# Two graph attention layers with gating, residuals and layer normalisation

A Trainium2 kernel in Tile, and a series of changes to it. Each change is traced through the code, then its result is given.

Phase A computes the first layer and the second layer's value projection over 32 pairs of 128-row tiles, and phase B the rest of the second over 16 quads. Each 768-wide projection in `by_token` or `by_feature` is done as seven block products, in the order of `TURNS`, on sums and differences of 384-wide blocks. `Beat` fixes the issue order: `product` emits matmuls, then one `tick()` runs the previous product's read, then the work in `soon`, then one step of each generator line whose count is 0. Attention runs as such lines beside the products, with ScalarE doing tanh and exponentials, VectorE and GpSimd the arithmetic, and phase A's PSUM shared by the `dense` tiles, `turn` and `f_ps`. Semaphores follow from tracked reads and writes in the order the code traces them, and the `held` flags keep two tiles from using the first 768 columns of `turn`, or `f_ps`, together.

## The inputs

The reference program's inputs, by name, type and shape:

~~~text
x: float32 [128, 64, 768]
adj: bool [128, 64, 64]
L0_gnn_W: float32 [12, 768, 64]
L0_gnn_b: float32 [64]
L0_gnn_w_src: float32 [12, 64, 1]
L0_gnn_w_dst: float32 [12, 64, 1]
L0_gnn_H_w: float32 [768, 768]
L0_gnn_H_b: float32 [768]
L1_gnn_Wq: float32 [768, 768]
L1_gnn_bq: float32 [768]
L1_gnn_Wk: float32 [768, 768]
L1_gnn_bk: float32 [768]
L1_gnn_Wv: float32 [768, 768]
L1_gnn_bv: float32 [768]
L1_gnn_Wf: float32 [768, 768]
L1_gnn_bf: float32 [768]
~~~

## The kernel

This version passes the check below.

~~~python
import math
from contextlib import ExitStack
import concourse.bass as bass
import concourse.tile as tile
from concourse import mybir
from concourse._compat import with_exitstack
from concourse.masks import make_identity
F32 = mybir.dt.float32
U8 = mybir.dt.uint8
AF = mybir.ActivationFunctionType
ALU = mybir.AluOpType
AX = mybir.AxisListType
PSUM = bass.MemoryType.PSUM
DRAM = bass.MemoryType.DRAM
P = 128
N = 64
D = 768
KC = D // P
KH = KC // 2
HALF = D // 2
H0, E0 = 12, 64
H1, E1 = 6, 128
BANK = 512
EP = E0 + 2
LEAKY = 0.2
EPS = 1e-5
NEG = -float(2**60)
X11, X12, X21, X22, S1, S2, S3, S4 = range(8)
W11, W21, W22, T1, T2, T3, N4 = range(7)
PLACES = {X11: 0, X12: 1, X22: 2, S1: 3, S2: 4, S3: 5, S4: 6}
TURNS = (
    ("P1", 0, X11, W11),
    ("P6", 1, S2, T2),
    ("P5", 2, S1, T1),
    ("P2", 0, X12, W21),
    ("P7", 1, S3, T3),
    ("P3", 2, S4, W22),
    ("P4", 1, X22, N4),
)
class Beat:
    def __init__(self):
        self.lines = []
        self.soon = []
        self.due = None
    def start(self, line, after=0):
        self.lines.append([after, line])
    def product(self, emit, then):
        emit()
        self.tick()
        self.due = then
    def tick(self):
        due, self.due = self.due, None
        soon, self.soon = self.soon, []
        if due:
            due()
        for work in soon:
            work()
        for line in list(self.lines):
            if line[0] > 0:
                line[0] -= 1
                continue
            wait = next(line[1], None)
            if wait is None:
                self.lines.remove(line)
            else:
                line[0] = wait - 1
    def until(self, there):
        while not there():
            self.tick()
    def drain(self):
        while self.due or self.soon or self.lines:
            self.tick()
@with_exitstack
def two_layers(
    ctx: ExitStack,
    tc: tile.TileContext,
    x: bass.AP,
    xT: bass.AP,
    adj: bass.AP,
    w0: bass.AP,
    b0: bass.AP,
    w_src: bass.AP,
    w_dst: bass.AP,
    h_w: bass.AP,
    h_b: bass.AP,
    wq: bass.AP,
    bq: bass.AP,
    wk: bass.AP,
    bk: bass.AP,
    wv: bass.AP,
    bv: bass.AP,
    wf: bass.AP,
    bf: bass.AP,
    out: bass.AP,
):
    nc = tc.nc
    n_tiles = x.shape[0] // P
    n_quads = n_tiles // 4
    n_pairs = n_tiles // 2
    beat = Beat()
    const = ctx.enter_context(tc.tile_pool(name="const", bufs=1))
    wpool = ctx.enter_context(tc.tile_pool(name="weights", bufs=3))
    dram = ctx.enter_context(tc.tile_pool(name="dram", bufs=1, space=DRAM))
    dense = ctx.enter_context(tc.tile_pool(name="dense", bufs=4, space=PSUM))
    tiny = ctx.enter_context(tc.tile_pool(name="tiny", bufs=3))
    def sb(pool, shape, tag, name, bufs=None, dtype=F32):
        return pool.tile(shape, dtype, tag=tag, name=name, bufs=bufs)
    ident = const.tile([P, P], F32, name="ident")
    make_identity(nc, ident)
    power = const.tile([P, 1], F32, name="power")
    nc.vector.memset(power, -0.5)
    three = const.tile([P, 1], F32, name="three")
    nc.vector.memset(three, 3.0)
    bv_sb = const.tile([P, KC], F32, name="bv_sb")
    bq_sb = const.tile([P, H1], F32, name="bq_sb")
    bk_sb = const.tile([P, H1], F32, name="bk_sb")
    def prepared(w, name, queue, engine):
        t = sb(wpool, [P, 7, KH, HALF], "w", name)
        blocks = w.rearrange("(k c p) (m n) -> k m p c n", k=2, p=P, m=2)
        for at, k, m in ((W11, 0, 0), (W21, 1, 0), (W22, 1, 1), (T3, 0, 1)):
            queue.dma_start(t[:, at], blocks[k, m])
        yield t
        engine.tensor_tensor(t[:, T1], t[:, T3], t[:, W11], ALU.subtract)
        yield 1
        engine.tensor_tensor(t[:, T2], t[:, W22], t[:, T1], ALU.subtract)
        yield 1
        engine.tensor_tensor(t[:, T3], t[:, W22], t[:, T3], ALU.subtract)
        engine.tensor_tensor(t[:, N4], t[:, W21], t[:, T2], ALU.subtract)
    def at_once(steps):
        t = next(steps)
        for _ in steps:
            pass
        return t
    def heads(ap, n):
        return ap.rearrange("p (h e) -> p h e", h=n)
    def over_heads(ap, n):
        return ap.unsqueeze(1).to_broadcast([P, n, ap.shape[1]])
    def per_head(ap, k):
        return ap.unsqueeze(2).to_broadcast([P, ap.shape[1], k])
    def row(w, name, pool):
        t = pool.tile([P, w.shape[0]], F32, name=name)
        nc.sync.dma_start(t, w.partition_broadcast(P))
        return t
    def sums_of_tokens(engine, s, b11, b12, b21, b22):
        engine.tensor_tensor(s[:, 0], b21, b22, ALU.add)
        engine.tensor_tensor(s[:, 1], s[:, 0], b11, ALU.subtract)
        yield 1
        engine.tensor_tensor(s[:, 2], b11, b21, ALU.subtract)
        engine.tensor_tensor(s[:, 3], b12, s[:, 1], ALU.subtract)
    def by_token(name, blocks, w, reads):
        sums = [sb(dense, [P, BANK], "dense", f"{name}{i}") for i in range(3)]
        begun = set()
        for what, to, xb, wb in TURNS:
            ps = sums[to][:, 0:HALF]
            def emit():
                for c in range(KH):
                    nc.tensor.matmul(
                        ps,
                        lhsT=blocks[xb][:, c, :],
                        rhs=w[:, wb, c, :],
                        start=(c == 0 and to not in begun),
                        stop=(c == KH - 1),
                        skip_group_check=True,
                    )
            read = reads[what]
            beat.product(emit, lambda read=read, ps=ps: read(ps))
            begun.add(to)
    def variance_to_scale(y, eps, name):
        stats = tiny.tile([P, 2, nc.vector.BN_STATS_DIM], F32, tag="stats", name=f"st_{name}")
        for i in range(2):
            nc.vector.bn_stats(stats[:, i, :], y[:, i * HALF : (i + 1) * HALF])
        mv = tiny.tile([P, nc.vector.BN_AGGR_DIM], F32, tag="mv", name=f"mv_{name}")
        nc.vector.bn_aggr(mv, stats.rearrange("p a b -> p (a b)"))
        rs = tiny.tile([P, 2], F32, tag="rs", name=f"rs_{name}")
        nc.vector.tensor_scalar(rs[:, 0:1], mv[:, 1:2], eps, None, ALU.add)
        nc.vector.tensor_scalar(rs[:, 1:2], mv[:, 0:1], -1.0, None, ALU.mult)
        yield rs
        nc.gpsimd.tensor_tensor(rs[:, 0:1], rs[:, 0:1], power, ALU.pow)
        nc.gpsimd.tensor_tensor(rs[:, 1:2], rs[:, 1:2], rs[:, 0:1], ALU.mult)
    x1_there = [dram.tile([P, D], F32, name=f"x1_there_{t}") for t in range(n_tiles)]
    v_there = [dram.tile([P, D], F32, name=f"v_there_{t}") for t in range(n_tiles)]
    ops_there = [dram.tile([P, 2, 7 * KH, P], F32, name=f"ops_there_{q}") for q in range(n_quads)]
    ready = {}
    def phase_a(pa, ps_a, dst_pool):
        w0_sb = at_once(prepared(w0, "w0_sb", nc.scalar, nc.vector))
        def load_xT(p):
            t = sb(pa, [P, KC, 2, P], "xT", f"xT_{p}", 1)
            nc.sync.dma_start(t, xT[:, p])
            return [t[:, 0:KH, 0], t[:, KH:KC, 0], t[:, 0:KH, 1], t[:, KH:KC, 1]]
        def x_blocks(p):
            b = load_xT(p)
            s = sb(pa, [P, 4, KH, P], "sx", f"sx_{p}", 1)
            yield 3
            yield from sums_of_tokens(nc.gpsimd, s, *b)
            blocks[p] = b + [s[:, i] for i in range(4)]
        blocks = {}
        beat.start(x_blocks(0))
        w_dst_sb = row(w_dst, "w_dst_sb", pa)
        w_src_sb = row(w_src, "w_src_sb", pa)
        b0_sb = row(b0, "b0_sb", pa)
        h_b_sb = row(h_b, "h_b_sb", pa)
        h_w_line = prepared(h_w, "h_w_sb", nc.scalar, nc.vector)
        h_w_sb = next(h_w_line)
        nc.sync.dma_start(bv_sb, bv.rearrange("(c p) -> p c", p=P))
        nc.sync.dma_start(bq_sb, bq.rearrange("(c p) -> p c", p=P))
        nc.sync.dma_start(bk_sb, bk.rearrange("(c p) -> p c", p=P))
        wv_line = prepared(wv, "wv_sb", nc.scalar, nc.vector)
        wv_sb = next(wv_line)
        beat.start(h_w_line, 4)
        beat.start(wv_line, 11)
        def tmp(name):
            return sb(pa, [P, D], "tmp", name, 8)
        def part(name):
            return sb(pa, [P, HALF], "part", name, 8)
        def tiles_of(p):
            return 4 * (p // 2) + p % 2, 4 * (p // 2) + p % 2 + 2
        def hidden(p, A, B):
            for S in (A, B):
                t = S["t"]
                S["h"] = sb(pa, [P, H0, EP], "h", f"h_{t}", 3)
                S["th"] = tmp(f"th_{t}")
                nc.gpsimd.memset(S["h"][:, :, E0 : E0 + 1], 1.0)
            u = {}
            def h_of(S, m):
                return S["h"][:, 6 * m : 6 * m + 6, 0:E0]
            def th_of(S, m):
                return heads(S["th"][:, m * HALF : (m + 1) * HALF], 6)
            def half_done(S, m):
                beat.soon.append(lambda: nc.scalar.activation(th_of(S, m), h_of(S, m), AF.Tanh))
            def p1(ps):
                u[1] = part(f"h1_{p}")
                nc.scalar.copy(u[1], ps)
            def p6(ps):
                u[2] = part(f"h2_{p}")
                nc.vector.tensor_tensor(u[2], u[1], ps, ALU.add)
            def p2(ps):
                nc.scalar.copy(h_of(A, 0), heads(ps, 6))
                nc.scalar.activation(th_of(A, 0), heads(ps, 6), AF.Tanh)
            def p5(ps):
                u[3] = part(f"h3_{p}")
                nc.vector.tensor_tensor(u[3], u[1], ps, ALU.add)
            def p7(ps):
                nc.vector.tensor_tensor(h_of(B, 1), heads(u[3], 6), heads(ps, 6), ALU.add)
                half_done(B, 1)
            def p4(ps):
                nc.vector.tensor_tensor(h_of(B, 0), heads(u[1], 6), heads(ps, 6), ALU.add)
                half_done(B, 0)
                beat.start(attend(B), 2)
            def p3(ps):
                nc.vector.tensor_tensor(h_of(A, 1), heads(u[2], 6), heads(ps, 6), ALU.add)
                half_done(A, 1)
                beat.start(attend(A), 1)
            by_token(f"h_{p}_", blocks[p], w0_sb, dict(P1=p1, P2=p2, P3=p3, P4=p4, P5=p5, P6=p6, P7=p7))
        def gate(p, A, B):
            for S in (A, B):
                t = S["t"]
                S["g"] = sb(pa, [P, D], "gate", f"g_{t}", 2)
                S["x"] = sb(pa, [P, D], "x", f"x_{t}", 2)
                nc.sync.dma_start(S["x"], x[t * P : (t + 1) * P, :])
            u = {}
            def g_of(S, m):
                return S["g"][:, m * HALF : (m + 1) * HALF]
            def done(S):
                g = S["g"]
                def steps():
                    nc.scalar.activation(g, g, AF.Tanh, scale=0.5)
                    yield 1
                    S["xg"] = tmp(f"xg_{S['t']}")
                    nc.scalar.activation(S["xg"], g, AF.Identity, bias=three, scale=-1.0)
                    yield 1
                    nc.gpsimd.tensor_tensor(S["xg"], S["xg"], S["x"], ALU.mult)
                beat.start(steps(), 0)
            def p1(ps):
                u[1] = part(f"g1_{p}")
                nc.vector.tensor_tensor(u[1], h_b_sb[:, HALF:D], ps, ALU.add)
                u[4] = part(f"g4_{p}")
                nc.vector.tensor_tensor(u[4], h_b_sb[:, 0:HALF], ps, ALU.add)
            def p6(ps):
                u[2] = part(f"g2_{p}")
                nc.vector.tensor_tensor(u[2], u[1], ps, ALU.add)
            def p2(ps):
                nc.vector.tensor_tensor(g_of(A, 0), h_b_sb[:, 0:HALF], ps, ALU.add)
            def p5(ps):
                u[3] = part(f"g3_{p}")
                nc.vector.tensor_tensor(u[3], u[1], ps, ALU.add)
            def p7(ps):
                nc.vector.tensor_tensor(g_of(B, 1), u[3], ps, ALU.add)
            def p4(ps):
                nc.vector.tensor_tensor(g_of(B, 0), u[4], ps, ALU.add)
                done(B)
            def p3(ps):
                nc.vector.tensor_tensor(g_of(A, 1), u[2], ps, ALU.add)
                done(A)
            by_token(f"g_{p}_", blocks[p], h_w_sb, dict(P1=p1, P2=p2, P3=p3, P4=p4, P5=p5, P6=p6, P7=p7))
        def value(p):
            A, B = tiles_of(p)
            u = {}
            def kept(t, m, name):
                r = part(name)
                to = v_there[t][:, m * HALF : (m + 1) * HALF]
                beat.soon.append(lambda: nc.sync.dma_start(to, r))
                return r
            def p1(ps):
                u[1] = part(f"v1_{p}")
                nc.scalar.copy(u[1], ps)
            def p6(ps):
                u[2] = part(f"v2_{p}")
                nc.vector.tensor_tensor(u[2], u[1], ps, ALU.add)
            def p2(ps):
                nc.scalar.copy(kept(A, 0, f"v11_{p}"), ps)
            def p5(ps):
                u[3] = part(f"v3_{p}")
                nc.vector.tensor_tensor(u[3], u[1], ps, ALU.add)
            def p7(ps):
                nc.vector.tensor_tensor(kept(B, 1, f"v22_{p}"), u[3], ps, ALU.add)
            def p4(ps):
                nc.vector.tensor_tensor(kept(B, 0, f"v21_{p}"), u[1], ps, ALU.add)
            def p3(ps):
                nc.vector.tensor_tensor(kept(A, 1, f"v12_{p}"), u[2], ps, ALU.add)
            by_token(f"v_{p}_", x1_blocks.pop(p), wv_sb, dict(P1=p1, P2=p2, P3=p3, P4=p4, P5=p5, P6=p6, P7=p7))
        def attend(S):
            t, h, th = S["t"], S["h"], S["th"]
            bias, src, top, up, low = S["aside"]
            bc = tmp(f"bc_{t}")
            nc.gpsimd.tensor_tensor(bc, th, w_dst_sb, ALU.mult)
            yield 1
            dst = tiny.tile([P, H0], F32, tag="dst", name=f"dst_{t}")
            nc.vector.tensor_reduce(dst, heads(bc, H0), AX.X, ALU.add)
            yield 1
            there = sb(dst_pool, [P, H0], "dst", f"there_{t}", 4)
            nc.sync.dma_start(there, dst)
            for b in range(2):
                rows = slice(b * N, (b + 1) * N)
                nc.sync.dma_start(
                    bc[rows, :],
                    there[rows, :].rearrange("j h -> (j h)").partition_broadcast(N),
                )
            nc.gpsimd.tensor_tensor(th, th, w_src_sb, ALU.mult)
            yield 1
            nc.vector.tensor_scalar(bias, S["a8"], 1.0, -NEG, ALU.subtract, ALU.mult)
            yield 1
            nc.vector.tensor_reduce(src, heads(th, H0), AX.X, ALU.add)
            yield 1
            d = tmp(f"d_{t}")
            dh = heads(d, H0)
            nc.vector.tensor_tensor(
                dh, bc.rearrange("p (j h) -> p h j", h=H0), over_heads(bias, H0), ALU.add
            )
            yield 1
            m = tiny.tile([P, 2, H0], F32, tag="m0", name=f"m0_{t}")
            nc.vector.tensor_reduce(m[:, 0], dh, AX.X, ALU.max)
            nc.vector.tensor_tensor(m[:, 1], m[:, 0], src, ALU.add)
            nc.vector.tensor_tensor(top, m[:, 0], src, ALU.add)
            nc.vector.scalar_tensor_tensor(m[:, 1], top, LEAKY, m[:, 1], ALU.mult, ALU.max)
            nc.vector.tensor_tensor(up, src, m[:, 1], ALU.subtract)
            nc.vector.scalar_tensor_tensor(low, src, LEAKY, m[:, 1], ALU.mult, ALU.subtract)
            nc.gpsimd.tensor_tensor(
                h[:, :, 0:E0], h[:, :, 0:E0], over_heads(b0_sb, H0), ALU.add
            )
            yield 1
            e = tmp(f"e_{t}")
            nc.vector.scalar_tensor_tensor(heads(e, H0), dh, LEAKY, per_head(low, N), ALU.mult, ALU.add)
            nc.vector.tensor_tensor(dh, dh, per_head(up, N), ALU.add)
            yield 1
            nc.scalar.activation(e, e, AF.Exp)
            nc.scalar.activation(d, d, AF.Exp)
            hx = sb(pa, [P, 6, EP], "hx", f"hx_{t}", 2)
            hp = h.rearrange("p (c r) e -> p r c e", r=2)
            nc.sync.dma_start(hx[0:N, :, 0 : E0 + 1], hp[N:P, 0, :, 0 : E0 + 1])
            nc.sync.dma_start(hx[N:P, :, 0 : E0 + 1], hp[0:N, 1, :, 0 : E0 + 1])
            yield 1
            nc.vector.tensor_tensor(d, d, e, ALU.max)
            yield 1
            while held["turn"]:
                yield 1
            sT_ps = turn
            held["turn"] = True
            for c in range(KC):
                nc.tensor.transpose(sT_ps[:, c * P : (c + 1) * P], d[:, c * P : (c + 1) * P], ident)
            yield 1
            sT = tmp(f"sT_{t}")
            nc.scalar.copy(sT, sT_ps[:, 0:D])
            held["turn"] = False
            yield 1
            while held["f"]:
                yield 1
            held["f"] = True
            f_ps = sb(ps_a, [P, 2 * BANK], "f", f"f_ps_{t}", 1)
            for hd in range(H0):
                r = hd % 2
                at = r * BANK + hd // 2 * EP
                for b in range(2):
                    rows = slice(r * N, (r + 1) * N)
                    nc.tensor.matmul(
                        f_ps[b * N : (b + 1) * N, at : at + E0 + 1],
                        lhsT=sT[rows, hd // 2 * P + b * N : hd // 2 * P + (b + 1) * N],
                        rhs=(h[rows, hd, 0 : E0 + 1] if r == b else hx[rows, hd // 2, 0 : E0 + 1]),
                        start=True,
                        stop=True,
                    )
                if hd == 5:
                    yield 1
            yield 1
            f_ps = f_ps.rearrange("p (r n) -> p r n", r=2)[:, :, 0 : 6 * EP]
            f_ps = f_ps.rearrange("p r (c e) -> p r c e", c=6)
            r = tiny.tile([P, 2, 6, 1], F32, tag="r0", name=f"r0_{t}")
            nc.vector.reciprocal(r, f_ps[:, :, :, E0 : E0 + 1])
            f = sb(pa, [P, D], "y", f"f_{t}", 3)
            nc.vector.tensor_tensor(
                f.rearrange("p (c r e) -> p r c e", r=2, c=6),
                f_ps[:, :, :, 0:E0],
                r.to_broadcast([P, 2, 6, E0]),
                ALU.mult,
            )
            held["f"] = False
            e = tmp(f"elu_{t}")
            nc.vector.tensor_scalar(e, f, 0.0, None, ALU.min)
            yield 1
            nc.scalar.activation(e, e, AF.Exp)
            yield 1
            nc.vector.scalar_tensor_tensor(f, e, -1.0, f, ALU.add, ALU.max)
            nc.vector.scalar_tensor_tensor(f, S["g"], 1.0, f, ALU.add, ALU.mult)
            nc.vector.tensor_tensor(f, f, S["xg"], ALU.add)
            yield 1
            scale = variance_to_scale(f, 4.0 * EPS, f"0_{t}")
            rs = next(scale)
            yield 1
            next(scale, None)
            yield 1
            nc.scalar.activation(f, f, AF.Identity, bias=rs[:, 1:2], scale=rs[:, 0:1])
            yield 1
            nc.sync.dma_start(x1_there[t], f)
            while held["turn"]:
                yield 1
            x1T_ps = turn
            held["turn"] = True
            for c in range(KC):
                nc.tensor.transpose(x1T_ps[:, c * P : (c + 1) * P], f[:, c * P : (c + 1) * P], ident)
            yield 1
            p, side = S["p"], S["side"]
            if p not in x1_all:
                x1_all[p] = sb(pa, [P, 8, KH, P], "x1b", f"x1b_{p}", 1)
            xo = x1_all[p]
            nc.scalar.copy(
                xo[:, 2 * side : 2 * side + 2].rearrange("p k c t -> p (k c t)"), x1T_ps[:, 0:D]
            )
            held["turn"] = False
            turned[p] = turned.get(p, 0) + 1
            if turned[p] == 2:
                yield 1
                yield from sums_of_tokens(nc.gpsimd, xo[:, S1 : S4 + 1], *[xo[:, i] for i in range(4)])
                x1_blocks[p] = [xo[:, i] for i in range(8)]
                yield 1
                there = ops_there[p // 2][:, p % 2]
                nc.sync.dma_start(there[:, 0 : 2 * KH], xo[:, 0:2].rearrange("p k c t -> p (k c) t"))
                nc.sync.dma_start(there[:, 2 * KH : 7 * KH], xo[:, 3:8].rearrange("p k c t -> p (k c) t"))
        x1_all, x1_blocks, turned = {}, {}, {}
        turn = ps_a.tile([P, 2 * BANK], F32, name="turn")
        held = {"turn": False, "f": False}
        def masks(p, A, B):
            a8 = sb(pa, [P, 2, N], "a8", f"a8_{p}", 2, U8)
            q, i = p // 2, p % 2
            nc.sync.dma_start(a8, adj[:, q, i : i + 3 : 2, :])
            for i, S in enumerate((A, B)):
                at = D + i * P
                parts = [turn[:, at : at + N]]
                parts += [turn[:, at + N + k * H0 : at + N + (k + 1) * H0] for k in range(4)]
                S["aside"], S["a8"] = parts, a8[:, i]
        for p in range(n_pairs):
            ta, tb = tiles_of(p)
            A = {"t": ta, "p": p, "side": 0}
            B = {"t": tb, "p": p, "side": 1}
            masks(p, A, B)
            beat.until(lambda: p in blocks)
            hidden(p, A, B)
            gate(p, A, B)
            blocks.pop(p)
            if p + 1 < n_pairs:
                beat.start(x_blocks(p + 1), 1)
            if p:
                beat.until(lambda: p - 1 in x1_blocks)
                value(p - 1)
        for name, w in (("wq_sb", wq), ("wk_sb", wk)):
            ready[name] = prepared(w, name, nc.scalar, nc.gpsimd)
            ready[name] = next(ready[name]), beat.start(ready[name], 6)
        beat.until(lambda: n_pairs - 1 in x1_blocks)
        value(n_pairs - 1)
        beat.drain()
    with (
        tc.tile_pool(name="pa", bufs=1) as pa,
        tc.tile_pool(name="ps_a", bufs=1, space=PSUM) as ps_a,
        tc.tile_pool(name="dst_there", bufs=1, space=DRAM) as dst_pool,
        tc.manual_schedule(),
    ):
        phase_a(pa, ps_a, dst_pool)
    def phase_b(pb, ps_b):
        wq_sb, wk_sb = ready["wq_sb"][0], ready["wk_sb"][0]
        wf_sb = at_once(prepared(wf, "wf_sb", nc.scalar, nc.gpsimd))
        bf_sb = row(bf, "bf_sb", pb)
        def last_bias():
            for m, parts in enumerate((((0, W11), (1, W21)), ((0, W11), (0, T1), (1, W22)))):
                ps = sb(dense, [P, BANK], "dense", f"bias_ps_{m}")[:, 0:HALF]
                steps = [(k * KH + c, wb, c) for k, wb in parts for c in range(KH)]
                for i, (at, wb, c) in enumerate(steps):
                    nc.tensor.matmul(
                        ps,
                        lhsT=bv_sb[:, at : at + 1].to_broadcast([P, P]),
                        rhs=wf_sb[:, wb, c, :],
                        start=(i == 0),
                        stop=(i == len(steps) - 1),
                    )
                to = bf_sb[:, m * HALF : (m + 1) * HALF]
                nc.vector.tensor_tensor(to, to, ps, ALU.add)
        def part(name):
            return sb(pb, [P, HALF], "part", name, 8)
        def load_block(q, k):
            t = sb(pb, [P, KH, 2, P], f"ops{k}", f"ops_{q}_{k}", 1)
            at = PLACES[k] * KH
            for i in range(2):
                nc.sync.dma_start(t[:, :, i, :], ops_there[q][:, i, at : at + KH, :])
            return t.rearrange("p c i t -> p c (i t)")
        def load(Q):
            q = Q["q"]
            a8 = sb(pb, [P, 4, N], "a8", f"a8b_{q}", 2, U8)
            nc.sync.dma_start(a8, adj[:, q])
            bias = sb(pb, [P, 4, N], "bias", f"biasb_{q}", 2)
            nc.vector.tensor_scalar(bias, a8, 1.0, -NEG, ALU.subtract, ALU.mult)
            Q["bias"] = bias
            Q["v"] = []
            for i in range(4):
                v = sb(pb, [P, 2, HALF], "v", f"v_{q}_{i}", 4)
                there = v_there[4 * q + i].rearrange("(b j) n -> j b n", b=2)
                for r in range(2):
                    nc.sync.dma_start(v[r * N : (r + 1) * N], there[:, :, r * HALF : (r + 1) * HALF])
                Q["v"].append(v)
        def by_feature(name, blocks, w, f, b_sb, r, then=None):
            sums = [sb(dense, [P, BANK], "dense", f"{name}{i}") for i in range(3)]
            begun = set()
            lo, hi = b_sb[:, f : f + 1], b_sb[:, f + 3 : f + 4]
            T = 2 * P
            u = {}
            def more(i, ps):
                u[i] = part(f"{name}u{i}")[:, 0:T]
                nc.vector.tensor_tensor(u[i], u[1], ps, ALU.add)
            def p1(ps):
                u[1] = part(f"{name}u1")[:, 0:T]
                nc.scalar.copy(u[1], ps)
            def p2(ps):
                nc.scalar.activation(r[:, 0, 0:T], ps, AF.Identity, bias=lo)
            def p7(ps):
                nc.vector.scalar_tensor_tensor(r[:, 1, T : 2 * T], ps, hi, u[3], ALU.add, ALU.add)
            def p4(ps):
                nc.vector.scalar_tensor_tensor(r[:, 0, T : 2 * T], ps, lo, u[1], ALU.add, ALU.add)
            def p3(ps):
                nc.vector.scalar_tensor_tensor(r[:, 1, 0:T], ps, hi, u[2], ALU.add, ALU.add)
            reads = dict(P1=p1, P2=p2, P3=p3, P4=p4, P5=lambda ps: more(3, ps), P6=lambda ps: more(2, ps), P7=p7)
            for what, to, xb, wb in TURNS:
                ps = sums[to][:, 0:T]
                def emit():
                    for c in range(KH):
                        nc.tensor.matmul(
                            ps,
                            lhsT=w[:, wb, c, f * P : (f + 1) * P],
                            rhs=blocks[xb][:, c, :],
                            start=(c == 0 and to not in begun),
                            stop=(c == KH - 1),
                            skip_group_check=True,
                        )
                read = reads[what]
                beat.product(emit, lambda read=read, ps=ps: read(ps))
                begun.add(to)
                if then:
                    then(xb)
        def slab(Q, f, qT, kT):
            q = Q["q"]
            s_ps = sb(ps_b, [P, 4, 2, N], "s", f"s_ps_{q}_{f}", 1)
            for r in range(2):
                for i in range(4):
                    for b in range(2):
                        at = slice(i * P + b * N, i * P + (b + 1) * N)
                        nc.tensor.matmul(
                            s_ps[b * N : (b + 1) * N, i, r, :],
                            lhsT=qT[:, r, at],
                            rhs=kT[:, r, at],
                            start=True,
                            stop=True,
                        )
            yield 1
            s = sb(pb, [P, 4, 2, N], "s", f"s_{q}_{f}", 2)
            s3 = s.rearrange("p i r j -> p (i r) j")
            nc.vector.tensor_tensor(
                s, s_ps, Q["bias"].unsqueeze(2).to_broadcast([P, 4, 2, N]), ALU.add
            )
            m = tiny.tile([P, 8], F32, tag="m1", name=f"m1_{q}_{f}")
            nc.vector.tensor_reduce(m, s3, AX.X, ALU.max)
            yield 1
            nc.vector.tensor_tensor(s3, s3, per_head(m, N), ALU.subtract)
            yield 1
            nc.scalar.activation(s, s, AF.Exp, scale=1.0 / math.sqrt(E1))
            yield 1
            d = tiny.tile([P, 8], F32, tag="d1", name=f"d1_{q}_{f}")
            nc.vector.tensor_reduce(d, s3, AX.X, ALU.add)
            rd = tiny.tile([P, 8], F32, tag="r1", name=f"r1_{q}_{f}")
            nc.vector.reciprocal(rd, d)
            yield 1
            nc.vector.tensor_tensor(s3, s3, per_head(rd, N), ALU.mult)
            yield 1
            sT_ps = sb(ps_b, [P, 4, P], "turned", f"sT1_ps_{q}_{f}", 1)
            for i in range(4):
                nc.tensor.transpose(sT_ps[:, i, :], s[:, i].rearrange("p r j -> p (r j)"), ident)
            yield 1
            sT = sb(pb, [P, 4, P], "sT", f"sT1_{q}_{f}", 2)
            nc.scalar.copy(sT, sT_ps)
            yield 1
            c_ps = sb(ps_b, [P, 2, 4, P], "c", f"c_ps_{q}_{f}", 1)
            for i in range(4):
                for r in range(2):
                    rows = slice(r * N, (r + 1) * N)
                    for b in range(2):
                        nc.tensor.matmul(
                            c_ps[:, r, i, b * N : (b + 1) * N],
                            lhsT=Q["v"][i][rows, b, f * E1 : (f + 1) * E1],
                            rhs=sT[rows, i, b * N : (b + 1) * N],
                            start=True,
                            stop=True,
                        )
            yield 1
            if f == 0:
                Q["c"] = [sb(pb, [P, 2, KH, 2, P], "cT", f"cT_{q}_{i}", 3) for i in range(2)]
            for i in range(2):
                to = Q["c"][i][:, :, f]
                src = c_ps.rearrange("p r (k i) t -> p r i k t", i=2)[:, :, i]
                (nc.scalar.copy if i == 0 else nc.vector.tensor_copy)(to, src)
            if f == 2:
                Q["done"] = True
                if q + 1 < n_quads:
                    load(quads[q + 1])
        def operands(Q, i):
            while not Q.get("done"):
                yield 1
            q, c = Q["q"], Q["c"][i]
            s = sb(pb, [P, 4, KH, P], "sc", f"sc_{q}_{i}", 2)
            b = [c[:, 0, :, 0], c[:, 1, :, 0], c[:, 0, :, 1], c[:, 1, :, 1]]
            yield from sums_of_tokens(nc.vector, s, *b)
            Q["ob", i] = b + [s[:, k] for k in range(4)]
        def rows_of(Q, i):
            q = Q["q"]
            for k in range(2):
                t = 4 * q + 2 * k + i
                y = sb(pb, [P, D], "y", f"y_{t}", 4)
                nc.sync.dma_start(y, x1_there[t])
                Q["y", i, k] = y
            yield 2
            for k in range(2):
                y = Q["y", i, k]
                nc.gpsimd.tensor_tensor(y, y, bf_sb, ALU.add)
                yield 1
        def output(Q, i):
            q = Q["q"]
            ya, yb = Q["y", i, 0], Q["y", i, 1]
            lo, hi = slice(0, HALF), slice(HALF, D)
            u = {}
            name = f"o_{q}_{i}_"
            def with_rows(k, of, y, m):
                def work():
                    u[k] = part(f"{name}{k}")
                    nc.gpsimd.tensor_tensor(u[k], u[of], y[:, m], ALU.add)
                beat.soon.append(work)
            def p1(ps):
                u[1] = part(f"{name}1")
                nc.scalar.copy(u[1], ps)
                with_rows(4, 1, yb, lo)
            def p6(ps):
                u[2] = part(f"{name}2")
                nc.vector.tensor_tensor(u[2], u[1], ps, ALU.add)
                with_rows(5, 2, ya, hi)
            def p2(ps):
                nc.vector.tensor_tensor(ya[:, lo], ya[:, lo], ps, ALU.add)
            def p5(ps):
                u[3] = part(f"{name}3")
                nc.vector.tensor_tensor(u[3], u[1], ps, ALU.add)
                with_rows(6, 3, yb, hi)
            def p7(ps):
                nc.vector.tensor_tensor(yb[:, hi], u[6], ps, ALU.add)
            def p4(ps):
                nc.vector.tensor_tensor(yb[:, lo], u[4], ps, ALU.add)
                beat.start(normed(yb, 4 * q + 2 + i), 0)
            def p3(ps):
                nc.vector.tensor_tensor(ya[:, hi], u[5], ps, ALU.add)
                beat.start(normed(ya, 4 * q + i), 0)
            by_token(name, Q["ob", i], wf_sb, dict(P1=p1, P2=p2, P3=p3, P4=p4, P5=p5, P6=p6, P7=p7))
        def normed(y, t):
            scale = variance_to_scale(y, EPS, f"1_{t}")
            rs = next(scale)
            yield 1
            next(scale, None)
            yield 1
            nc.scalar.activation(y, y, AF.Identity, bias=rs[:, 1:2], scale=rs[:, 0:1])
            yield 1
            nc.sync.dma_start(out[t * P : (t + 1) * P, :], y)
        blocks = {xb: load_block(0, xb) for _, _, xb, _ in TURNS}
        quads = {q: {"q": q} for q in range(n_quads)}
        Q, before = quads[0], None
        load(Q)
        last_bias()
        for q in range(n_quads + 1):
            for f in range(3):
                if q < n_quads:
                    qT = sb(pb, [P, 2, 4 * P], "qT", f"qT_{q}_{f}", 1)
                    by_feature(f"q_{q}_{f}_", blocks, wq_sb, f, bq_sb, qT)
                if f < 2 and before:
                    beat.start(operands(before, f))
                    beat.start(rows_of(before, f))
                if q < n_quads:
                    kT = sb(pb, [P, 2, 4 * P], "kT", f"kT_{q}_{f}", 1)
                    then = None
                    if f == 2 and q + 1 < n_quads:
                        then = lambda xb: blocks.update({xb: load_block(q + 1, xb)})
                    by_feature(f"k_{q}_{f}_", blocks, wk_sb, f, bk_sb, kT, then)
                    beat.start(slab(Q, f, qT, kT), 1)
                if f < 2 and before:
                    beat.until(lambda: ("ob", f) in before)
                    output(before, f)
            before, Q = Q, quads.get(q + 1)
        beat.drain()
    with (
        tc.tile_pool(name="pb", bufs=1) as pb,
        tc.tile_pool(name="ps_b", bufs=1, space=PSUM) as ps_b,
        tc.manual_schedule(),
    ):
        phase_b(pb, ps_b)
def kernel(**inputs):
    import numpy as np
    import concourse.bacc as bacc
    from concourse.bass_utils import run_bass_kernel_spmd
    def of(name, shape=None):
        a = np.asarray(inputs[name])
        return a if shape is None else a.reshape(shape)
    tokens = 128 * 64
    quads = tokens // P // 4
    arrays = {
        "x": of("x", (tokens, D)),
        "xT": of("x", (quads, 2, 2, P, KC, P)).transpose(5, 0, 2, 4, 1, 3).reshape(P, 2 * quads, KC, 2, P),
        "adj": of("adj").reshape(quads, 4, P, N).transpose(2, 0, 1, 3),
        "w0": of("L0_gnn_W").transpose(1, 0, 2).reshape(D, D),
        "b0": of("L0_gnn_b"),
        "w_src": of("L0_gnn_w_src", (D,)),
        "w_dst": of("L0_gnn_w_dst", (D,)),
        "h_w": of("L0_gnn_H_w").T,
        "h_b": of("L0_gnn_H_b"),
        "wq": of("L1_gnn_Wq"),
        "bq": of("L1_gnn_bq"),
        "wk": of("L1_gnn_Wk"),
        "bk": of("L1_gnn_bk"),
        "wv": of("L1_gnn_Wv"),
        "bv": of("L1_gnn_bv"),
        "wf": of("L1_gnn_Wf"),
        "bf": of("L1_gnn_bf"),
    }
    arrays = {f"in_{k}": np.ascontiguousarray(v) for k, v in arrays.items()}
    nc = bacc.Bacc("TRN2", target_bir_lowering=False, num_devices=1)
    args = [
        nc.dram_tensor(k, v.shape, mybir.dt.from_np(v.dtype), kind="ExternalInput").ap()
        for k, v in arrays.items()
    ]
    args.append(nc.dram_tensor("out", (tokens, D), F32, kind="ExternalOutput").ap())
    with tile.TileContext(nc) as tc:
        two_layers(tc, *args)
    r = run_bass_kernel_spmd(nc, [arrays], core_ids=[0])
    return r.results[0]["out"].reshape(128, N, D)
~~~

## The check

Each version is built for the chip and then run in the instruction-level simulator with its race detector on. The run must end, and the outputs must be finite and agree with the reference within bounds. A version can fail by a data race (a PSUM bank conflict among them), a semaphore race, a deadlock, NaN or inf, wrong values, a read of memory that it has not written, or a refusal by the build. The simulator fills memory that was never written with NaN and refuses most reads of bytes that still belong to an earlier tile. Tile gives a tile its slot at its first write; tiles of one tag take their slots in the order in which the code first writes them, while other ready work may be reordered; a deadlock over slots is found when the kernel is built.

## Change 1, to the kernel above

~~~diff
--- before.py
+++ after.py
@@ -141,9 +141,10 @@
         t = pool.tile([P, w.shape[0]], F32, name=name)
         nc.sync.dma_start(t, w.partition_broadcast(P))
         return t
-    def sums_of_tokens(engine, s, b11, b12, b21, b22):
-        engine.tensor_tensor(s[:, 0], b21, b22, ALU.add)
-        engine.tensor_tensor(s[:, 1], s[:, 0], b11, ALU.subtract)
+    def sums_of_tokens(engine, s, b11, b12, b21, b22, first=None):
+        first = first or engine
+        first.tensor_tensor(s[:, 0], b21, b22, ALU.add)
+        first.tensor_tensor(s[:, 1], s[:, 0], b11, ALU.subtract)
         yield 1
         engine.tensor_tensor(s[:, 2], b11, b21, ALU.subtract)
         engine.tensor_tensor(s[:, 3], b12, s[:, 1], ALU.subtract)
@@ -245,11 +246,11 @@
             def p4(ps):
                 nc.vector.tensor_tensor(h_of(B, 0), heads(u[1], 6), heads(ps, 6), ALU.add)
                 half_done(B, 0)
-                beat.start(attend(B), 2)
+                beat.start(attend(B), 1)
             def p3(ps):
                 nc.vector.tensor_tensor(h_of(A, 1), heads(u[2], 6), heads(ps, 6), ALU.add)
                 half_done(A, 1)
-                beat.start(attend(A), 1)
+                beat.start(attend(A), 0)
             by_token(f"h_{p}_", blocks[p], w0_sb, dict(P1=p1, P2=p2, P3=p3, P4=p4, P5=p5, P6=p6, P7=p7))
         def gate(p, A, B):
             for S in (A, B):
@@ -320,7 +321,7 @@
             by_token(f"v_{p}_", x1_blocks.pop(p), wv_sb, dict(P1=p1, P2=p2, P3=p3, P4=p4, P5=p5, P6=p6, P7=p7))
         def attend(S):
             t, h, th = S["t"], S["h"], S["th"]
-            bias, src, top, up, low = S["aside"]
+            bias, src, top, low = S["aside"]
             bc = tmp(f"bc_{t}")
             nc.gpsimd.tensor_tensor(bc, th, w_dst_sb, ALU.mult)
             yield 1
@@ -347,12 +348,12 @@
                 dh, bc.rearrange("p (j h) -> p h j", h=H0), over_heads(bias, H0), ALU.add
             )
             yield 1
-            m = tiny.tile([P, 2, H0], F32, tag="m0", name=f"m0_{t}")
+            m = tiny.tile([P, 3, H0], F32, tag="m0", name=f"m0_{t}")
             nc.vector.tensor_reduce(m[:, 0], dh, AX.X, ALU.max)
             nc.vector.tensor_tensor(m[:, 1], m[:, 0], src, ALU.add)
             nc.vector.tensor_tensor(top, m[:, 0], src, ALU.add)
             nc.vector.scalar_tensor_tensor(m[:, 1], top, LEAKY, m[:, 1], ALU.mult, ALU.max)
-            nc.vector.tensor_tensor(up, src, m[:, 1], ALU.subtract)
+            nc.vector.tensor_tensor(m[:, 2], src, m[:, 1], ALU.subtract)
             nc.vector.scalar_tensor_tensor(low, src, LEAKY, m[:, 1], ALU.mult, ALU.subtract)
             nc.gpsimd.tensor_tensor(
                 h[:, :, 0:E0], h[:, :, 0:E0], over_heads(b0_sb, H0), ALU.add
@@ -360,17 +361,22 @@
             yield 1
             e = tmp(f"e_{t}")
             nc.vector.scalar_tensor_tensor(heads(e, H0), dh, LEAKY, per_head(low, N), ALU.mult, ALU.add)
-            nc.vector.tensor_tensor(dh, dh, per_head(up, N), ALU.add)
-            yield 1
+            def exps(first):
+                for hd in range(first, first + 4):
+                    nc.scalar.activation(dh[:, hd], dh[:, hd], AF.Exp, bias=m[:, 2, hd : hd + 1])
+            exps(0)
+            yield 1
+            exps(4)
             nc.scalar.activation(e, e, AF.Exp)
-            nc.scalar.activation(d, d, AF.Exp)
             hx = sb(pa, [P, 6, EP], "hx", f"hx_{t}", 2)
             hp = h.rearrange("p (c r) e -> p r c e", r=2)
             nc.sync.dma_start(hx[0:N, :, 0 : E0 + 1], hp[N:P, 0, :, 0 : E0 + 1])
             nc.sync.dma_start(hx[N:P, :, 0 : E0 + 1], hp[0:N, 1, :, 0 : E0 + 1])
             yield 1
+            exps(8)
+            yield 1
             nc.vector.tensor_tensor(d, d, e, ALU.max)
-            yield 1
+            yield 2
             while held["turn"]:
                 yield 1
             sT_ps = turn
@@ -414,17 +420,18 @@
             )
             held["f"] = False
             e = tmp(f"elu_{t}")
-            nc.vector.tensor_scalar(e, f, 0.0, None, ALU.min)
-            yield 1
-            nc.scalar.activation(e, e, AF.Exp)
+            yield 1
+            nc.scalar.activation(e, f, AF.Relu, scale=-1.0)
+            nc.scalar.activation(e, e, AF.Exp, scale=-1.0)
             yield 1
             nc.vector.scalar_tensor_tensor(f, e, -1.0, f, ALU.add, ALU.max)
+            yield 1
             nc.vector.scalar_tensor_tensor(f, S["g"], 1.0, f, ALU.add, ALU.mult)
+            yield 1
             nc.vector.tensor_tensor(f, f, S["xg"], ALU.add)
             yield 1
             scale = variance_to_scale(f, 4.0 * EPS, f"0_{t}")
             rs = next(scale)
-            yield 1
             next(scale, None)
             yield 1
             nc.scalar.activation(f, f, AF.Identity, bias=rs[:, 1:2], scale=rs[:, 0:1])
@@ -448,8 +455,10 @@
             turned[p] = turned.get(p, 0) + 1
             if turned[p] == 2:
                 yield 1
-                yield from sums_of_tokens(nc.gpsimd, xo[:, S1 : S4 + 1], *[xo[:, i] for i in range(4)])
                 x1_blocks[p] = [xo[:, i] for i in range(8)]
+                yield from sums_of_tokens(
+                    nc.gpsimd, xo[:, S1 : S4 + 1], *x1_blocks[p][0:4], first=nc.vector
+                )
                 yield 1
                 there = ops_there[p // 2][:, p % 2]
                 nc.sync.dma_start(there[:, 0 : 2 * KH], xo[:, 0:2].rearrange("p k c t -> p (k c) t"))
@@ -464,7 +473,7 @@
             for i, S in enumerate((A, B)):
                 at = D + i * P
                 parts = [turn[:, at : at + N]]
-                parts += [turn[:, at + N + k * H0 : at + N + (k + 1) * H0] for k in range(4)]
+                parts += [turn[:, at + N + k * H0 : at + N + (k + 1) * H0] for k in range(3)]
                 S["aside"], S["a8"] = parts, a8[:, i]
         for p in range(n_pairs):
             ta, tb = tiles_of(p)
~~~

The change starts `attend` one beat earlier, moves the `up` exponentials to per-head ScalarE calls biased from `m`, rewrites the ELU, and publishes `x1_blocks[p]` before its sums. Two things are to be checked: whether both halves of `th` are written by code issued before `attend` first reads `th`, and whether each of S1 to S4 is written before the product in `value` that reads it.

`tick()` runs the pending read, then the work that `soon` held when the tick began, then the lines. For tile A, `p2` writes columns 0 to 383 of `th` itself. In the tick of `p3`, `half_done(A, 1)` appends the tanh of columns 384 to 767 to the fresh `beat.soon`, which only the next tick empties. `beat.start(attend(A), 0)` adds a line with count 0, and `list(self.lines)` is taken after `due()`, so the same tick steps it. Its `nc.gpsimd.tensor_tensor(bc, th, w_dst_sb, ALU.mult)` reads all 768 columns one tick before that tanh is issued. No earlier write of columns 384 to 767 exists for it to wait on.

Tile B starts with count 1, so its tanh comes first.

The tick that sets `x1_blocks[p]` also issues S1 and S2; the next issues S3 and S4. `value` reads X11, S2, S1, X12, S3, S4 in that order, and its first product's tick already covers S3 and S4. The sums are in time. In pair 0, `attend(A)` multiplies 384 columns of a fresh `tmp` slot that nothing has written.

Verdict: it reads memory that it has not written, or goes out of bounds.

Result: the version read memory that it had not written, or went out of bounds.

~~~text
RuntimeError: Attempt to read data for sbuf tensor th_0_277 (id: 23) accessed memory that's partially uninitialized
~~~

## Change 2, to the kernel above

~~~diff
--- before.py
+++ after.py
@@ -141,9 +141,10 @@
         t = pool.tile([P, w.shape[0]], F32, name=name)
         nc.sync.dma_start(t, w.partition_broadcast(P))
         return t
-    def sums_of_tokens(engine, s, b11, b12, b21, b22):
-        engine.tensor_tensor(s[:, 0], b21, b22, ALU.add)
-        engine.tensor_tensor(s[:, 1], s[:, 0], b11, ALU.subtract)
+    def sums_of_tokens(engine, s, b11, b12, b21, b22, first=None):
+        first = first or engine
+        first.tensor_tensor(s[:, 0], b21, b22, ALU.add)
+        first.tensor_tensor(s[:, 1], s[:, 0], b11, ALU.subtract)
         yield 1
         engine.tensor_tensor(s[:, 2], b11, b21, ALU.subtract)
         engine.tensor_tensor(s[:, 3], b12, s[:, 1], ALU.subtract)
@@ -244,12 +245,12 @@
                 half_done(B, 1)
             def p4(ps):
                 nc.vector.tensor_tensor(h_of(B, 0), heads(u[1], 6), heads(ps, 6), ALU.add)
-                half_done(B, 0)
-                beat.start(attend(B), 2)
+                nc.scalar.activation(th_of(B, 0), h_of(B, 0), AF.Tanh)
+                beat.start(attend(B), 1)
             def p3(ps):
                 nc.vector.tensor_tensor(h_of(A, 1), heads(u[2], 6), heads(ps, 6), ALU.add)
-                half_done(A, 1)
-                beat.start(attend(A), 1)
+                nc.scalar.activation(th_of(A, 1), h_of(A, 1), AF.Tanh)
+                beat.start(attend(A), 0)
             by_token(f"h_{p}_", blocks[p], w0_sb, dict(P1=p1, P2=p2, P3=p3, P4=p4, P5=p5, P6=p6, P7=p7))
         def gate(p, A, B):
             for S in (A, B):
@@ -320,7 +321,7 @@
             by_token(f"v_{p}_", x1_blocks.pop(p), wv_sb, dict(P1=p1, P2=p2, P3=p3, P4=p4, P5=p5, P6=p6, P7=p7))
         def attend(S):
             t, h, th = S["t"], S["h"], S["th"]
-            bias, src, top, up, low = S["aside"]
+            bias, src, top, low = S["aside"]
             bc = tmp(f"bc_{t}")
             nc.gpsimd.tensor_tensor(bc, th, w_dst_sb, ALU.mult)
             yield 1
@@ -347,12 +348,12 @@
                 dh, bc.rearrange("p (j h) -> p h j", h=H0), over_heads(bias, H0), ALU.add
             )
             yield 1
-            m = tiny.tile([P, 2, H0], F32, tag="m0", name=f"m0_{t}")
+            m = tiny.tile([P, 3, H0], F32, tag="m0", name=f"m0_{t}")
             nc.vector.tensor_reduce(m[:, 0], dh, AX.X, ALU.max)
             nc.vector.tensor_tensor(m[:, 1], m[:, 0], src, ALU.add)
             nc.vector.tensor_tensor(top, m[:, 0], src, ALU.add)
             nc.vector.scalar_tensor_tensor(m[:, 1], top, LEAKY, m[:, 1], ALU.mult, ALU.max)
-            nc.vector.tensor_tensor(up, src, m[:, 1], ALU.subtract)
+            nc.vector.tensor_tensor(m[:, 2], src, m[:, 1], ALU.subtract)
             nc.vector.scalar_tensor_tensor(low, src, LEAKY, m[:, 1], ALU.mult, ALU.subtract)
             nc.gpsimd.tensor_tensor(
                 h[:, :, 0:E0], h[:, :, 0:E0], over_heads(b0_sb, H0), ALU.add
@@ -360,17 +361,22 @@
             yield 1
             e = tmp(f"e_{t}")
             nc.vector.scalar_tensor_tensor(heads(e, H0), dh, LEAKY, per_head(low, N), ALU.mult, ALU.add)
-            nc.vector.tensor_tensor(dh, dh, per_head(up, N), ALU.add)
-            yield 1
+            def exps(first):
+                for hd in range(first, first + 4):
+                    nc.scalar.activation(dh[:, hd], dh[:, hd], AF.Exp, bias=m[:, 2, hd : hd + 1])
+            exps(0)
+            yield 1
+            exps(4)
             nc.scalar.activation(e, e, AF.Exp)
-            nc.scalar.activation(d, d, AF.Exp)
             hx = sb(pa, [P, 6, EP], "hx", f"hx_{t}", 2)
             hp = h.rearrange("p (c r) e -> p r c e", r=2)
             nc.sync.dma_start(hx[0:N, :, 0 : E0 + 1], hp[N:P, 0, :, 0 : E0 + 1])
             nc.sync.dma_start(hx[N:P, :, 0 : E0 + 1], hp[0:N, 1, :, 0 : E0 + 1])
             yield 1
+            exps(8)
+            yield 1
             nc.vector.tensor_tensor(d, d, e, ALU.max)
-            yield 1
+            yield 2
             while held["turn"]:
                 yield 1
             sT_ps = turn
@@ -414,17 +420,18 @@
             )
             held["f"] = False
             e = tmp(f"elu_{t}")
-            nc.vector.tensor_scalar(e, f, 0.0, None, ALU.min)
-            yield 1
-            nc.scalar.activation(e, e, AF.Exp)
+            yield 1
+            nc.scalar.activation(e, f, AF.Relu, scale=-1.0)
+            nc.scalar.activation(e, e, AF.Exp, scale=-1.0)
             yield 1
             nc.vector.scalar_tensor_tensor(f, e, -1.0, f, ALU.add, ALU.max)
+            yield 1
             nc.vector.scalar_tensor_tensor(f, S["g"], 1.0, f, ALU.add, ALU.mult)
+            yield 1
             nc.vector.tensor_tensor(f, f, S["xg"], ALU.add)
             yield 1
             scale = variance_to_scale(f, 4.0 * EPS, f"0_{t}")
             rs = next(scale)
-            yield 1
             next(scale, None)
             yield 1
             nc.scalar.activation(f, f, AF.Identity, bias=rs[:, 1:2], scale=rs[:, 0:1])
@@ -448,8 +455,10 @@
             turned[p] = turned.get(p, 0) + 1
             if turned[p] == 2:
                 yield 1
-                yield from sums_of_tokens(nc.gpsimd, xo[:, S1 : S4 + 1], *[xo[:, i] for i in range(4)])
                 x1_blocks[p] = [xo[:, i] for i in range(8)]
+                yield from sums_of_tokens(
+                    nc.gpsimd, xo[:, S1 : S4 + 1], *x1_blocks[p][0:4], first=nc.vector
+                )
                 yield 1
                 there = ops_there[p // 2][:, p % 2]
                 nc.sync.dma_start(there[:, 0 : 2 * KH], xo[:, 0:2].rearrange("p k c t -> p (k c) t"))
@@ -464,7 +473,7 @@
             for i, S in enumerate((A, B)):
                 at = D + i * P
                 parts = [turn[:, at : at + N]]
-                parts += [turn[:, at + N + k * H0 : at + N + (k + 1) * H0] for k in range(4)]
+                parts += [turn[:, at + N + k * H0 : at + N + (k + 1) * H0] for k in range(3)]
                 S["aside"], S["a8"] = parts, a8[:, i]
         for p in range(n_pairs):
             ta, tb = tiles_of(p)
~~~

The change issues the last tanh of each tile inside `p3` and `p4`, starts `attend` one beat earlier, splits the exponentials of `d` by head, and publishes `x1_blocks[p]` before its sums. Two things are to be checked: whether every product in `value` is issued after the sum it reads, and whether both halves of `th` are written before the first multiply in `attend` reads them.

In the tick that sets `x1_blocks[p]`, the same generator goes on to issue S1 and S2 on VectorE and stops at `yield 1`; the next tick issues S3 and S4 on GpSimd. `beat.until` tests its condition only between ticks, so S1 and S2 are issued before `value` emits anything. `TURNS` makes the first product read X11, and the tick inside it covers S3 and S4. S2 and S1 are read by products two and three, S3 and S4 by five and six. Each matmul is traced after the write it needs and waits for it.

For tile A, `p2` writes columns 0 to 383 of `th` and `p3` issues the tanh of 384 to 767 before `beat.start(attend(A), 0)`; the line is stepped after `due()` returns. For tile B, `p7` queues its half for the tick of `p3`, and `p4` issues the other half directly. Count 1 puts `attend(B)` one tick later.

`exps(0)`, `exps(4)` and `exps(8)` cover all 12 heads before the max with `e`.

Verdict: it passes the check.

Result: the version passed the check.

## Change 3, on top of change 2

~~~diff
--- before.py
+++ after.py
@@ -373,24 +373,15 @@
             nc.sync.dma_start(hx[0:N, :, 0 : E0 + 1], hp[N:P, 0, :, 0 : E0 + 1])
             nc.sync.dma_start(hx[N:P, :, 0 : E0 + 1], hp[0:N, 1, :, 0 : E0 + 1])
             yield 1
-            exps(8)
-            yield 1
             nc.vector.tensor_tensor(d, d, e, ALU.max)
-            yield 2
-            while held["turn"]:
-                yield 1
-            sT_ps = turn
-            held["turn"] = True
+            yield 1
+            sT_ps = sb(ps_a, [P, 2 * BANK], "turned", f"sT_ps_{t}", 1)
             for c in range(KC):
                 nc.tensor.transpose(sT_ps[:, c * P : (c + 1) * P], d[:, c * P : (c + 1) * P], ident)
             yield 1
             sT = tmp(f"sT_{t}")
             nc.scalar.copy(sT, sT_ps[:, 0:D])
-            held["turn"] = False
-            yield 1
-            while held["f"]:
-                yield 1
-            held["f"] = True
+            yield 1
             f_ps = sb(ps_a, [P, 2 * BANK], "f", f"f_ps_{t}", 1)
             for hd in range(H0):
                 r = hd % 2
@@ -418,16 +409,13 @@
                 r.to_broadcast([P, 2, 6, E0]),
                 ALU.mult,
             )
-            held["f"] = False
             e = tmp(f"elu_{t}")
-            yield 1
-            nc.scalar.activation(e, f, AF.Relu, scale=-1.0)
-            nc.scalar.activation(e, e, AF.Exp, scale=-1.0)
+            nc.vector.tensor_scalar(e, f, 0.0, None, ALU.min)
+            yield 1
+            nc.scalar.activation(e, e, AF.Exp)
             yield 1
             nc.vector.scalar_tensor_tensor(f, e, -1.0, f, ALU.add, ALU.max)
-            yield 1
             nc.vector.scalar_tensor_tensor(f, S["g"], 1.0, f, ALU.add, ALU.mult)
-            yield 1
             nc.vector.tensor_tensor(f, f, S["xg"], ALU.add)
             yield 1
             scale = variance_to_scale(f, 4.0 * EPS, f"0_{t}")
~~~

The change drops the `exps(8)` call, restores the earlier ELU, gives the `d` transposes a "turned" PSUM tile, and removes the `held` guards around that tile and `f_ps`. Two things are to be checked: whether all twelve heads of `d` are exponentiated before the max with `e`, and whether `dense`, `turn`, "turned" and "f" together fit the eight PSUM banks.

`exps(0)` covers heads 0 to 3 of `dh` and `exps(4)` heads 4 to 7, each with `bias=m[:, 2, hd : hd + 1]`. No further call stands before `nc.vector.tensor_tensor(d, d, e, ALU.max)`. Heads 8 to 11 therefore reach the max as raw sums of `bc` and `bias`, without `m[:, 2]` and without the exponential, and their attention weights would be wrong. A run would show that, but the build places the PSUM pools before anything runs.

The Trainium skill's page on PSUM gives a partition 8 banks of 2 KiB. `dense` has `bufs=4` and tiles of `[P, BANK]`, 512 fp32 or one bank each, and it stays open: 4 banks. In `ps_a`, `turn` remains, since `x1T_ps = turn` and the `aside` slices use it: 1024 fp32, 4 KiB, 2 banks. Tag "f" has one slot of 2 banks, and the new tag "turned" one slot of 2 more.

`ps_a` thus asks for 6 banks where 8 - 4 = 4 are free, so the pool cannot be placed.

Verdict: the build refuses it.

Result: the version was refused by the build.

~~~text
ValueError: Not enough space for pool "ps_a" with 12 kb per partition, max_allocated=0 in MemoryType.PSUM. There was 4 banks left
  Pool allocated at kernel.py:488
  line 765, in kernel: two_layers(tc, *args)
~~~

## Change 4, on top of change 2

~~~diff
--- before.py
+++ after.py
@@ -141,10 +141,9 @@
         t = pool.tile([P, w.shape[0]], F32, name=name)
         nc.sync.dma_start(t, w.partition_broadcast(P))
         return t
-    def sums_of_tokens(engine, s, b11, b12, b21, b22, first=None):
-        first = first or engine
-        first.tensor_tensor(s[:, 0], b21, b22, ALU.add)
-        first.tensor_tensor(s[:, 1], s[:, 0], b11, ALU.subtract)
+    def sums_of_tokens(engine, s, b11, b12, b21, b22):
+        engine.tensor_tensor(s[:, 0], b21, b22, ALU.add)
+        engine.tensor_tensor(s[:, 1], s[:, 0], b11, ALU.subtract)
         yield 1
         engine.tensor_tensor(s[:, 2], b11, b21, ALU.subtract)
         engine.tensor_tensor(s[:, 3], b12, s[:, 1], ALU.subtract)
@@ -245,12 +244,12 @@
                 half_done(B, 1)
             def p4(ps):
                 nc.vector.tensor_tensor(h_of(B, 0), heads(u[1], 6), heads(ps, 6), ALU.add)
-                nc.scalar.activation(th_of(B, 0), h_of(B, 0), AF.Tanh)
-                beat.start(attend(B), 1)
+                half_done(B, 0)
+                beat.start(attend(B), 2)
             def p3(ps):
                 nc.vector.tensor_tensor(h_of(A, 1), heads(u[2], 6), heads(ps, 6), ALU.add)
-                nc.scalar.activation(th_of(A, 1), h_of(A, 1), AF.Tanh)
-                beat.start(attend(A), 0)
+                half_done(A, 1)
+                beat.start(attend(A), 1)
             by_token(f"h_{p}_", blocks[p], w0_sb, dict(P1=p1, P2=p2, P3=p3, P4=p4, P5=p5, P6=p6, P7=p7))
         def gate(p, A, B):
             for S in (A, B):
@@ -456,9 +455,7 @@
             if turned[p] == 2:
                 yield 1
                 x1_blocks[p] = [xo[:, i] for i in range(8)]
-                yield from sums_of_tokens(
-                    nc.gpsimd, xo[:, S1 : S4 + 1], *x1_blocks[p][0:4], first=nc.vector
-                )
+                yield from sums_of_tokens(nc.gpsimd, xo[:, S1 : S4 + 1], *x1_blocks[p][0:4])
                 yield 1
                 there = ops_there[p // 2][:, p % 2]
                 nc.sync.dma_start(there[:, 0 : 2 * KH], xo[:, 0:2].rearrange("p k c t -> p (k c) t"))
~~~

The change returns the last tanh of each tile to `half_done`, starts `attend` one beat later, and puts all four sums of `x1_blocks` back on GpSimd. Two things are to be checked: whether both halves of `th` are written before `attend` first reads them, and whether each sum is issued before the product in `value` that reads it, given that `x1_blocks[p]` is set first.

`p3` runs as `due` in some tick T. There `half_done(A, 1)` puts the tanh of columns 384 to 767 into `beat.soon`, and `beat.start(attend(A), 1)` is counted from 1 to 0. Tick T+1 runs `soon` before the lines, so the tanh is issued ahead of the multiply `nc.gpsimd.tensor_tensor(bc, th, w_dst_sb, ALU.mult)`; `p2` wrote columns 0 to 383 earlier. For tile B, the half queued by `p7` is issued in tick T. `p4` runs in T+1 and its tanh in T+2, while the count of 2 lets `attend(B)` take its first step in T+3. Both halves are traced before each read, so the read waits for them.

`x1_blocks[p]` is set just before `yield from sums_of_tokens(...)`, and the same step issues S1 and S2 on GpSimd. `beat.until` looks only between ticks, so both precede the first product of `value`. That product reads X11, and its tick covers S3 and S4. Products two and three read S2 and S1; five and six read S3 and S4. Every sum is issued before its reader, whichever engine makes it.

Verdict: it passes the check.

Result: the version passed the check.

## Change 5, to the kernel above

~~~diff
--- before.py
+++ after.py
@@ -371,20 +371,13 @@
             yield 1
             nc.vector.tensor_tensor(d, d, e, ALU.max)
             yield 1
-            while held["turn"]:
-                yield 1
-            sT_ps = turn
-            held["turn"] = True
+            sT_ps = sb(ps_a, [P, 2 * BANK], "turned", f"sT_ps_{t}", 1)
             for c in range(KC):
                 nc.tensor.transpose(sT_ps[:, c * P : (c + 1) * P], d[:, c * P : (c + 1) * P], ident)
             yield 1
             sT = tmp(f"sT_{t}")
             nc.scalar.copy(sT, sT_ps[:, 0:D])
-            held["turn"] = False
-            yield 1
-            while held["f"]:
-                yield 1
-            held["f"] = True
+            yield 1
             f_ps = sb(ps_a, [P, 2 * BANK], "f", f"f_ps_{t}", 1)
             for hd in range(H0):
                 r = hd % 2
@@ -412,7 +405,6 @@
                 r.to_broadcast([P, 2, 6, E0]),
                 ALU.mult,
             )
-            held["f"] = False
             e = tmp(f"elu_{t}")
             nc.vector.tensor_scalar(e, f, 0.0, None, ALU.min)
             yield 1
~~~

The change gives the transposes of `d` their own "turned" PSUM tile in place of `turn`, and removes the `held["f"]` guard around `f_ps`. Two things are to be checked: whether one tile's `f_ps` matmuls and reads are all issued before another tile first writes the "f" slot, and whether `dense`, `turn`, "turned" and "f" together fit the eight PSUM banks.

With both guards gone, no `while` stands before `f_ps` in `attend`, so its steps fall one per tick. Counting the first multiply as step 0, the "f" slot is first written at step 12, gets heads 6 to 11 at step 13, and is read by VectorE at step 14. `p3` starts A with count 1 and `p4`, one tick later, starts B with count 2, so B trails by two ticks. B first writes "f" in A's tick 14, where A's line is earlier in `self.lines` and issues its reads first. The next pair's A starts at least 14 ticks after this A, seven products of `gate` and seven of `hidden`. The slot's uses do not interleave.

`dense` holds 4 slots of `[P, BANK]` fp32, 2 KiB each. The Trainium skill's PSUM page gives 8 banks of 2 KiB per partition, which leaves 4. `turn` is still allocated for `x1T_ps` and the `aside` slices: 1024 fp32, 2 banks. "turned" and "f" take 2 banks each. `ps_a` needs 6 banks, 12 KiB, against 4, so the build cannot place it.

Verdict: the build refuses it.

Result: the version was refused by the build.

~~~text
ValueError: Not enough space for pool "ps_a" with 12 kb per partition, max_allocated=0 in MemoryType.PSUM. There was 4 banks left
  Pool allocated at kernel.py:483
  line 760, in kernel: two_layers(tc, *args)
~~~

## Change 6, on top of change 2

~~~diff
--- before.py
+++ after.py
@@ -245,7 +245,7 @@
                 half_done(B, 1)
             def p4(ps):
                 nc.vector.tensor_tensor(h_of(B, 0), heads(u[1], 6), heads(ps, 6), ALU.add)
-                nc.scalar.activation(th_of(B, 0), h_of(B, 0), AF.Tanh)
+                half_done(B, 0)
                 beat.start(attend(B), 1)
             def p3(ps):
                 nc.vector.tensor_tensor(h_of(A, 1), heads(u[2], 6), heads(ps, 6), ALU.add)
~~~

The change defers the tanh of tile B's first half from `p4` to `beat.soon` through `half_done`, and leaves `attend(B)` starting with a count of 1. Two things are to be checked: whether that tanh is issued before the first multiply in `attend(B)` reads `th`, and whether it reads `h_of(B, 0)` before GpSimd adds `b0_sb` to `h`.

`p4` runs as `due` in some tick T. `half_done(B, 0)` appends its tanh to the list that tick T+1 will take, since tick T has already swapped `self.soon`. `beat.start(attend(B), 1)` adds a line that tick T only counts from 1 to 0. Tick T+1 runs `soon` first and the lines afterwards, so the tanh of columns 0 to 383 is issued before `nc.gpsimd.tensor_tensor(bc, th, w_dst_sb, ALU.mult)`. Columns 384 to 767 were queued by `p7` in tick T-2 and issued in T-1. The multiply is traced after both writes and waits for both.

The tanh reads `h_of(B, 0)` in tick T+1. In `attend(B)` the in-place add of `over_heads(b0_sb, H0)` stands in the step after six yields of 1, with no `while` among them, which is tick T+7. ScalarE's read is therefore traced six ticks before GpSimd's write of the same columns, and the tracked write-after-read keeps the add behind it. The tanh sees `h` without the bias.

Tile A keeps its tanh inside `p3`, ahead of its count-0 start.

Verdict: it passes the check.

Result: the version passed the check.
